# A change to a kernel

A Trainium2 kernel in Tile. Each change is traced through the code before it is run; then its result is given, and at the end why.

## The inputs

From the reference program:

~~~python
kernel_name = 'mk_adj_resnorm_d2_adj_512_c753b2'
def setup_inputs(seed: int = 0):
    np.random.seed(seed)
    _w = jnp.asarray
    def _rec_inputs():
        import jax
        import jax.numpy as jnp
        _gk = jax.random.key(seed)
        x = 7.22e-05 + 1 * jax.random.normal(jax.random.fold_in(_gk, 1), (128, 128, 512), jnp.float32)
        _w = (1.0 + jnp.arange(128, dtype=jnp.float32)) ** -0.5
        _w = _w / _w.mean()
        _pij = jnp.clip(0.03125 * _w[:, None] * _w[None, :], 0.0, 1.0)
        _a = jax.random.uniform(jax.random.fold_in(_gk, 2), (128, 128, 128)) < _pij
        adj = _a.astype(jnp.int32)
        return x, adj
    x, adj = _rec_inputs()
    def _L0_gnn_setup():
        import jax, jax.numpy as jnp
        import numpy as np
        EMBED_DIM = 512
        N_HEADS = 8
        HEAD_DIM = EMBED_DIM // N_HEADS
        NEG_INF = -1000000000.0
        key = jax.random.key(seed)
        ks = jax.random.split(key, 10)
        bs, n_agents = (64, 256)
        inputs = jax.random.normal(ks[0], (bs, n_agents, EMBED_DIM), dtype=jnp.float32)
        adj = jax.random.randint(ks[1], (bs, n_agents, n_agents), 0, 2, dtype=jnp.int32)
        s = 1.0 / np.sqrt(EMBED_DIM)
        Wq = jax.random.normal(ks[2], (EMBED_DIM, EMBED_DIM), dtype=jnp.float32) * s
        Wk = jax.random.normal(ks[3], (EMBED_DIM, EMBED_DIM), dtype=jnp.float32) * s
        Wv = jax.random.normal(ks[4], (EMBED_DIM, EMBED_DIM), dtype=jnp.float32) * s
        Wo = jax.random.normal(ks[5], (EMBED_DIM, EMBED_DIM), dtype=jnp.float32) * s
        bq = jnp.zeros((EMBED_DIM,), jnp.float32)
        bk = jnp.zeros((EMBED_DIM,), jnp.float32)
        bv = jnp.zeros((EMBED_DIM,), jnp.float32)
        bo = jnp.zeros((EMBED_DIM,), jnp.float32)
        return {'inputs': inputs, 'adj': adj, 'Wq': Wq, 'bq': bq, 'Wk': Wk, 'bk': bk, 'Wv': Wv, 'bv': bv, 'Wo': Wo, 'bo': bo}
    _L0_gnn_all = _L0_gnn_setup()
    _L0_gnn_in = {k: v for k, v in _L0_gnn_all.items() if k in ('Wq', 'bq', 'Wk', 'bk', 'Wv', 'bv', 'Wo', 'bo', )}
    del _L0_gnn_all
    def _L1_gnn_setup():
        import jax, jax.numpy as jnp
        import numpy as np
        ALPHA = 0.2
        def _leaky(x):
            return jnp.where(x >= 0, x, ALPHA * x)
        key = jax.random.key(seed)
        k1, k2, k3, k4 = jax.random.split(key, 4)
        B, N, F_in, F_out = (4, 2048, 512, 512)
        h = jax.random.normal(k1, (B, N, F_in), dtype=jnp.float32)
        W = jax.random.normal(k2, (F_in, F_out), dtype=jnp.float32) * 0.05
        a = jax.random.normal(k3, (2 * F_out, 1), dtype=jnp.float32) * 0.05
        adj = jax.random.randint(k4, (B, N, N), 0, 2, dtype=jnp.int32)
        return {'h': h, 'W': W, 'a': a, 'adj': adj}
    _L1_gnn_all = _L1_gnn_setup()
    _L1_gnn_in = {k: v for k, v in _L1_gnn_all.items() if k in ('W', 'a', )}
    del _L1_gnn_all
    return {
        "x": x,
        "adj": adj,
        "L0_gnn_Wq": _L0_gnn_in["Wq"],
        "L0_gnn_bq": _L0_gnn_in["bq"],
        "L0_gnn_Wk": _L0_gnn_in["Wk"],
        "L0_gnn_bk": _L0_gnn_in["bk"],
        "L0_gnn_Wv": _L0_gnn_in["Wv"],
        "L0_gnn_bv": _L0_gnn_in["bv"],
        "L0_gnn_Wo": _L0_gnn_in["Wo"],
        "L0_gnn_bo": _L0_gnn_in["bo"],
        "L1_gnn_W": _L1_gnn_in["W"],
        "L1_gnn_a": _L1_gnn_in["a"],
    }
~~~

## The kernel

This version passes the check below.

~~~python
from contextlib import ExitStack
import concourse.bass as bass
import concourse.tile as tile
from concourse import mybir
from concourse.masks import make_identity
from concourse._compat import with_exitstack
F32 = mybir.dt.float32
BF16 = mybir.dt.bfloat16
I32 = mybir.dt.int32
AF = mybir.ActivationFunctionType
ALU = mybir.AluOpType
AX = mybir.AxisListType
PSUM = bass.MemoryType.PSUM
H = 8
GROUP = 4
CHORES = 2
EPS = 1e-5
ALPHA = 0.2
BIG = -1e30
@with_exitstack
def kernel_body(
    ctx: ExitStack,
    tc: tile.TileContext,
    x: bass.AP,
    adj: bass.AP,
    Wq: bass.AP,
    bq: bass.AP,
    Wk: bass.AP,
    bk: bass.AP,
    Wv: bass.AP,
    bv: bass.AP,
    Wo: bass.AP,
    bo: bass.AP,
    W1: bass.AP,
    a1: bass.AP,
    out: bass.AP,
):
    nc = tc.nc
    B, P, D = x.shape
    assert P == 128 and B % GROUP == 0 and D == 4 * P
    NC = D // P
    HD = D // H
    HALF = D // 2
    QSCALE = 1.0 / float(HD) ** 0.5
    const = ctx.enter_context(tc.tile_pool(name="const", bufs=1))
    big = ctx.enter_context(tc.tile_pool(name="big", bufs=2))
    work = ctx.enter_context(tc.tile_pool(name="work", bufs=1))
    small = ctx.enter_context(tc.tile_pool(name="small", bufs=3))
    dram = ctx.enter_context(tc.tile_pool(name="dram", bufs=3, space=bass.MemoryType.DRAM))
    ps_mm = ctx.enter_context(tc.tile_pool(name="ps_mm", bufs=5, space=PSUM))
    ps_st = ctx.enter_context(tc.tile_pool(name="ps_st", bufs=1, space=PSUM))
    def psum(name):
        return ps_mm.tile([P, D], F32, name=name, tag="mm")
    ident = const.tile([P, P], F32, name="ident")
    make_identity(nc, ident)
    mhalf = const.tile([P, 1], F32, name="mhalf")
    nc.gpsimd.memset(mhalf, -0.5)
    b_rows = small.tile([2 * NC, P], F32, name="b_rows", tag="e", bufs=1)
    b_cols = const.tile([P, 2, NC], F32, name="b_cols")
    def turn_biases():
        p_b = psum("p_b")
        nc.tensor.transpose(p_b[:, : 2 * NC], b_rows, ident[: 2 * NC, : 2 * NC])
        nc.vector.tensor_scalar_mul(b_cols[:, 0, :], p_b[:, :NC], QSCALE)
        nc.vector.tensor_copy(b_cols[:, 1, :], p_b[:, NC : 2 * NC])
    def load_blocks(w, columns, queue, spread_rows=True):
        for o, t in enumerate(columns):
            if spread_rows:
                rows = w.rearrange("(q k c i) (o f) -> o q i k c f", q=4, k=2, c=2, o=2)
                for q in range(4):
                    queue.dma_start(t[32 * q : 32 * q + 32, :, :, :HALF], rows[o, q])
            else:
                rows = w.rearrange("(k c p) (o f) -> o k p c f", k=2, c=2, o=2)
                for k in range(2):
                    queue.dma_start(t[:, k, :, :HALF], rows[o, k])
    PLACE = (0, 1, 3, 6, 2, 5, 4)
    def right_blocks(t):
        return [
            lambda: nc.vector.tensor_sub(t[2], t[2], t[0]),
            lambda: nc.vector.tensor_sub(t[5], t[3], t[2]),
            lambda: nc.vector.tensor_sub(t[4], t[5], t[0]),
            lambda: nc.vector.tensor_sub(t[6], t[1], t[5]),
        ]
    def places(w):
        return [w[:, n] for n in range(7)]
    def columns(w):
        return w[:, 0:2], w[:, 2:4]
    wq = const.tile([P, 7, 2, HALF], F32, name="wq")
    wk = const.tile([P, 7, 2, HALF], F32, name="wk")
    wo = const.tile([P, 7, 2, HALF], F32, name="wo")
    w1 = const.tile([P, 7, 2, HALF + 1], F32, name="w1")
    wv = dram.tile([7, P, 2, HALF], F32, name="wv", bufs=1)
    bias_rows = const.tile([96, D], BF16, name="bias_rows")
    nc.gpsimd.memset(bias_rows, 0.0)
    ones = const.tile([96, P], BF16, name="ones")
    nc.gpsimd.memset(ones, 1.0)
    def load_wv():
        tiles = [big.tile([P, 2, 2, HALF], F32, name="wv_t", tag="v", bufs=3) for _ in range(3)]
        tiles.append(work.tile([P, 2, 2, HALF], F32, name="wv_t", tag="paT"))
        t = [tiles[n // 2][:, n % 2] for n in range(7)]
        load_blocks(Wv, tiles[:2], nc.sync)
        def write(n):
            return lambda: nc.sync.dma_start(wv[n], t[PLACE[n]])
        ops = right_blocks(t)
        return [write(0)] + ops + [write(n) for n in (4, 5, 1, 6, 3, 2)]
    def load_bias():
        bo_b = work.tile([P, D], F32, name="bo_b", tag="y")
        nc.sync.dma_start(bo_b, bo.partition_broadcast(P))
        ops = [lambda: nc.vector.tensor_sub(bo_b[:, HALF:], bo_b[:, HALF:], bo_b[:, :HALF])]
        def part(n):
            def split():
                row = slice(32 * n, 32 * n + 1)
                part = work.tile([P, D], BF16, name="b_part", tag="z")
                nc.vector.tensor_copy(part, bo_b)
                nc.vector.tensor_copy(bias_rows[row, :], part[row, :])
                nc.vector.tensor_sub(bo_b, bo_b, part)
            return split
        return ops + [part(n) for n in range(3)]
    def load_w1():
        load_blocks(W1, columns(w1), nc.sync)
        a_b = work.tile([P, 2, D], F32, name="a_b", tag="x1T")
        nc.sync.dma_start(
            a_b.rearrange("p s f -> p (s f)"),
            a1.rearrange("f o -> (f o)").partition_broadcast(P),
        )
        sums = small.tile([P, 2, 2, 2, 2], F32, name="wa", bufs=1)
        def dots(k, o, c):
            def run():
                for s in range(2):
                    scr = work.tile([P, HALF], F32, name="wa_scr", tag="y")
                    nc.vector.scalar_tensor_tensor(
                        scr,
                        w1[:, 2 * o + k, c, :HALF],
                        1.0,
                        a_b[:, s, o * HALF : (o + 1) * HALF],
                        op0=ALU.mult,
                        op1=ALU.mult,
                        accum_out=sums[:, s, k, o, c : c + 1],
                    )
            return run
        def last_column(k, o):
            def run():
                for c in range(2):
                    nc.vector.tensor_add(
                        w1[:, 2 * o + k, c, HALF:],
                        sums[:, o, k, 0, c : c + 1],
                        sums[:, o, k, 1, c : c + 1],
                    )
            return run
        every = [(k, o) for k in range(2) for o in range(2)]
        ops = [dots(k, o, c) for k, o in every for c in range(2)]
        return ops + [last_column(k, o) for k, o in every] + right_blocks(places(w1))
    X, XT, XS, Q, K, V, MF, PA, OT, X1T, X1, WH, ATT = ({} for _ in range(13))
    def spread(src):
        z = work.tile([P, 4, P], F32, name="xz", bufs=3)
        block = src.rearrange("(a i) (q e) -> q i a e", i=32, q=4)
        for q in range(4):
            nc.sync.dma_start(z[32 * q : 32 * q + 32], block[q])
        return z
    def transpose_blocks(dst, z):
        nc.vector.transpose(
            dst.rearrange("p c (a i) -> p a c i", i=32),
            z.rearrange("p a (c i) -> p a c i", i=32),
        )
    def load_x(b):
        X[b] = spread(x[b])
    def load_residual(b):
        X1[b] = work.tile([P, D], F32, name="x1", bufs=7)
        nc.sync.dma_start(X1[b], x[b])
    def transpose_x(b):
        g, j = divmod(b, GROUP)
        if j == 0:
            XT[g] = big.tile([P, NC, GROUP * P], F32, name="xT")
        transpose_blocks(XT[g][:, :, j * P : (j + 1) * P], X.pop(b))
    def sum_x(g):
        sums = big.tile([P, 3, 2, 2 * P], F32, name="xS")
        XS[g] = left_blocks(XT[g], sums)
    def load_pair(pair, tag):
        z = work.tile([P, 2, 4, P], F32, name="xz2", tag=tag)
        block = x[2 * pair : 2 * pair + 2].rearrange("b (a i) (q e) -> q i (b a) e", i=32, q=4)
        for q in range(4):
            nc.sync.dma_start(
                z[32 * q : 32 * q + 32].rearrange("p b a e -> p (b a) e"), block[q]
            )
        return z
    def left_blocks(xT, sums):
        xt = xT.rearrange("p (i c) (h t) -> p i h c t", i=2, h=2)
        a11, a12, a21, a22 = (xt[:, i, h] for h in range(2) for i in range(2))
        nc.gpsimd.tensor_add(sums[:, 0], a21, a22)
        nc.gpsimd.tensor_sub(sums[:, 1], sums[:, 0], a11)
        nc.gpsimd.tensor_sub(sums[:, 2], a11, a21)
        nc.gpsimd.tensor_sub(a21, a12, sums[:, 1])
        return (a11, a12, a21, a22, sums[:, 0], sums[:, 1], sums[:, 2])
    def strassen(bank, multiply, read, add):
        p, t = {}, {}
        def p1():
            p["y"] = bank("y")
            multiply(p["y"], 0, True)
            t[0] = read("t0", p["y"], 0)
        def p5():
            p["w"] = bank("w")
            multiply(p["w"], 4, True)
        def p6():
            multiply(p["y"], 5, False)
            t[2] = read("t2", p["y"], 1)
        def p2():
            p["x"] = bank("x")
            multiply(p["x"], 1, True)
            add(0, 0, p["x"], t[0])
        def p7():
            multiply(p["y"], 6, False)
            t[3] = read("t3", p["y"], 1)
            add(1, 1, p["w"], t[3])
        def p4():
            multiply(p["y"], 3, False)
            add(1, 0, p["y"], None)
        def p3():
            multiply(p["w"], 2, False)
            add(0, 1, p["w"], t[2])
        return [p1, p5, p6, p2, p7, p4, p3]
    def copy_out(dst, p, o, bias):
        if bias is None:
            nc.scalar.copy(dst, p)
            return
        for m in range(2):
            col = bias[:, 2 * o + m : 2 * o + m + 1]
            nc.scalar.activation(dst[:, m, :], p[:, m, :], AF.Identity, bias=col)
    def group_product(g, turn, weight, out, transposed_out, bias=None):
        def bank(role):
            tag = "abc"[("ywx".index(role) - turn) % 3]
            return ps_st.tile([P, 2, 2 * P], F32, name=f"st_{role}", tag=tag)
        def multiply(p, n, start):
            w, xs = weight(n), XS[g][n]
            for m in range(2):
                cols = slice(m * P, (m + 1) * P)
                for kc in range(2):
                    lhs, rhs = xs[:, kc, cols], w[:, kc, :]
                    if transposed_out:
                        lhs, rhs = w[:, kc, cols], xs[:, kc, :]
                    nc.tensor.matmul(
                        p[:, m, :],
                        lhs,
                        rhs,
                        start=start and m == 0 and kc == 0,
                        stop=True,
                        skip_group_check=True,
                    )
        def read(name, p, o):
            t = work.tile([P, 2, 2 * P], F32, name=f"st_{name}")
            copy_out(t, p, o, bias)
            return t
        def add(h, o, p, t):
            if t is None:
                copy_out(out(h, o), p, o, bias)
            else:
                nc.vector.tensor_add(out(h, o), p, t)
        return strassen(bank, multiply, read, add)
    def products(g):
        for h in range(2):
            Q[g, h] = big.tile([P, NC, HALF], F32, name="qT", bufs=4)
            K[g, h] = big.tile([P, NC, HALF], F32, name="kT", bufs=3)
            V[g, h] = big.tile([P, 2, D], F32, name="v", bufs=3)
        def features_first(dst):
            return lambda h, o: dst[g, h][:, 2 * o : 2 * o + 2, :]
        def tokens_first(dst):
            return lambda h, o: dst[g, h][:, :, o * HALF : (o + 1) * HALF]
        ring, todo = {}, [0, 4, 5, 1, 6, 3, 2]
        def fetch():
            if todo:
                n = todo.pop(0)
                ring[n] = work.tile([P, 2, HALF], F32, name="wv_n", bufs=3)
                nc.sync.dma_start(ring[n], wv[n])
        def fetched(n):
            fetch()
            return ring.pop(n)
        chains = [
            group_product(g, 3 * g, lambda n: wq[:, PLACE[n]], features_first(Q), True, b_cols[:, 0, :]),
            group_product(g, 3 * g + 1, lambda n: wk[:, PLACE[n]], features_first(K), True),
            group_product(g, 3 * g + 2, fetched, tokens_first(V), False),
        ]
        fetch_first = chains[1][0]
        def with_fetch():
            fetch_first()
            fetch()
            fetch()
        chains[1][0] = with_fetch
        order = [chains[0][n] for n in ((0, 3, 1, 2, 4) if g == 0 else range(5))]
        for n in range(2):
            order += [chains[n + 1][0], chains[n][6], chains[n][5]]
            order += chains[n + 1][1:5]
        return order + chains[2][5:]
    def pair_product(xs, w, add, bias=None):
        width = w.shape[-1]
        def multiply(p, n, start):
            if start and bias is not None and n in (0, 4):
                cols = slice(0, HALF) if n == 0 else slice(HALF, D)
                nc.tensor.matmul(
                    p[:, :width], ones, bias[:, cols], start=True, stop=True, skip_group_check=True
                )
                start = False
            for kc in range(2):
                nc.tensor.matmul(
                    p[:, :width],
                    xs[n][:, kc, :],
                    w[:, PLACE[n], kc, :],
                    start=start and kc == 0,
                    stop=True,
                    skip_group_check=True,
                )
        def read_out(name, p, o):
            t = work.tile([P, HALF + 1], F32, name=f"pr_{name}")
            nc.scalar.copy(t[:, :width], p[:, :width])
            return t[:, :width]
        return strassen(
            lambda role: psum(f"p_{role}"),
            multiply,
            read_out,
            lambda h, o, p, t: add(h, o, p[:, :width], t),
        )
    def load_mask(b):
        MF[b] = small.tile([P, P], I32, name="adj", bufs=2)
        nc.sync.dma_start(MF[b], adj[b])
    def mask_float(b):
        a = MF[b]
        MF[b] = small.tile([P, P], F32, name="mf", bufs=9)
        nc.scalar.copy(MF[b], a)
    def mask(b):
        nc.vector.tensor_scalar(MF[b], MF[b], 0.0, BIG, ALU.is_le, ALU.mult)
    class Softmax:
        def __init__(self, b):
            self.b = b
            q, k = (a[b // GROUP, b % GROUP // 2] for a in (Q, K))
            cols = slice(b % 2 * P, (b % 2 + 1) * P)
            self.lg = [psum(f"lg{r}").rearrange("p (c k) -> p c k", c=NC) for r in range(2)]
            for c in range(NC):
                for r in range(2):
                    rows = slice(r * HD, (r + 1) * HD)
                    nc.tensor.matmul(
                        self.lg[r][:, c, :], q[rows, c, cols], k[rows, c, cols], start=True, stop=True
                    )
        def maxima(self):
            self.pa = work.tile([P, 4, H, 32], F32, name="pa")
            by_head = self.pa.rearrange("p b h k -> p h b k")
            mf = MF[self.b].rearrange("p (b k) -> p b k", b=4)
            for r in range(2):
                nc.vector.tensor_add(
                    by_head[:, r * NC : (r + 1) * NC],
                    self.lg[r].rearrange("p c (b k) -> p c b k", b=4),
                    mf.unsqueeze(1).to_broadcast([P, NC, 4, 32]),
                )
            self.nmax = small.tile([P, H], F32, name="nmax")
            nc.vector.tensor_reduce(self.nmax, by_head, AX.XY, ALU.max, negate=True)
            self.sums = small.tile([P, H], F32, name="sums")
            self.rs = small.tile([P, H], F32, name="rs")
        def exp(self, *heads):
            for h in heads:
                nc.scalar.activation(
                    self.pa[:, :, h, :],
                    self.pa[:, :, h, :],
                    AF.Exp,
                    bias=self.nmax[:, h : h + 1],
                    accum_out=self.sums[:, h : h + 1],
                )
        def reciprocals(self, half):
            heads = slice(half * NC, (half + 1) * NC)
            nc.vector.reciprocal(self.rs[:, heads], self.sums[:, heads])
        def divide(self, *heads):
            for h in heads:
                nc.scalar.activation(
                    self.pa[:, :, h, :], self.pa[:, :, h, :], AF.Copy, scale=self.rs[:, h : h + 1]
                )
        def spread(self):
            d = dram.tile([P, 4, H * 32], F32, name="pa_dram")
            nc.sync.dma_start(d, self.pa.rearrange("p b h k -> p b (h k)"))
            self.paz = work.tile([P, 4, H * 32], F32, name="paz")
            block = d.rearrange("(a i) b e -> b i a e", i=32)
            for k in range(4):
                nc.sync.dma_start(self.paz[32 * k : 32 * k + 32], block[k])
        def transpose(self):
            self.paT = work.tile([P, H, P], F32, name="paT")
            nc.vector.transpose(
                self.paT.rearrange("p h (a i) -> p a h i", i=32),
                self.paz.rearrange("p a (h k) -> p a h k", k=32),
            )
    def attend(sm):
        b = sm.b
        v = V[b // GROUP, b % GROUP // 2][:, b % 2, :]
        p = psum("p_oT").rearrange("p (c q) -> p c q", c=NC)
        for c in range(NC):
            for r in range(2):
                h = 2 * c + r
                nc.tensor.matmul(
                    p[r * HD : (r + 1) * HD, c, :],
                    v[:, h * HD : (h + 1) * HD],
                    sm.paT[:, r * NC + c, :],
                    start=True,
                    stop=True,
                )
        pair, h = divmod(b, 2)
        def copy():
            if h == 0:
                OT[pair] = work.tile([P, NC, 2 * P], F32, name="oT")
            for c in range(NC):
                nc.scalar.activation(
                    OT[pair][:, c, h * P : (h + 1) * P],
                    p[:, c, :],
                    AF.Identity,
                    bias=b_cols[:, 1, c : c + 1],
                )
            if h == 1:
                sums = work.tile([P, 3, 2, P], F32, name="oS")
                OT[pair] = left_blocks(OT[pair], sums)
        return copy
    def norm_stats(src):
        st = small.tile([P, 6], F32, name="st")
        nc.vector.bn_stats(st, src)
        mv = small.tile([P, 2], F32, name="mv")
        nc.vector.bn_aggr(mv, st)
        with tc.high_priority(offset=400):
            ve = small.tile([P, 1], F32, name="ve")
            nc.gpsimd.tensor_scalar_add(ve, mv[:, 1:2], EPS)
            rstd = small.tile([P, 1], F32, name="rstd")
            nc.gpsimd.tensor_tensor(rstd, ve, mhalf, ALU.pow)
        return mv[:, 0:1], rstd
    def normalize(dst, stats):
        nc.vector.tensor_scalar(dst, dst, stats[0], stats[1], ALU.subtract, ALU.mult)
    def project_o(pair):
        y = {}
        def residual(b, o, src):
            dst = X1[b][:, o * HALF : (o + 1) * HALF] if o is not None else X1[b]
            nc.vector.scalar_tensor_tensor(dst, src, 0.0, dst, op0=ALU.max, op1=ALU.add)
        stats, d = {}, {}
        def store(h):
            b = 2 * pair + h
            normalize(X1[b], stats[h])
            d[h] = dram.tile([P, D], F32, name="x1_dram")
            nc.sync.dma_start(d[h], X1[b])
        def spread_both():
            store(0)
            for h in (1, 0):
                X[2 * pair + h, 1] = spread(d[h])
        def add(h, o, p, t):
            b = 2 * pair + h
            if h == 0:
                if o == 0:
                    y[0] = work.tile([P, D], F32, name="y")
                nc.vector.tensor_add(y[0][:, o * HALF : (o + 1) * HALF], p, t)
                if o == 1:
                    residual(b, None, y[0])
                    stats[0] = norm_stats(X1[b])
                    store(1)
                    later.append(spread_both)
            elif o == 1:
                nc.vector.tensor_add(t, p, t)
                residual(b, 1, t)
            else:
                residual(b, 0, p)
                stats[1] = norm_stats(X1[b])
        return pair_product(OT.pop(pair), wo, add, bias_rows)
    def transpose_x1(b):
        pair, h = divmod(b, 2)
        if h == 0:
            X1T[pair] = work.tile([P, NC, 2 * P], F32, name="x1T")
        transpose_blocks(X1T[pair][:, :, h * P : (h + 1) * P], X.pop((b, 1)))
        if h == 1:
            sums = work.tile([P, 3, 2, P], F32, name="x1S")
            X1T[pair] = left_blocks(X1T[pair], sums)
    def project_w(pair):
        for h in range(2):
            WH[2 * pair + h] = work.tile([P, 2, HALF + 1], F32, name="wh", bufs=4)
        def add(h, o, p, t):
            dst = WH[2 * pair + h][:, o, :]
            if t is None:
                nc.scalar.copy(dst, p)
            else:
                nc.vector.tensor_add(dst, p, t)
        return pair_product(X1T.pop(pair), w1, add)
    class EdgeSoftmax:
        def __init__(self, b):
            self.b = b
            s = WH[b][:, :, HALF : HALF + 1]
            self.p = psum("p_e").rearrange("p (c k) -> p c k", c=NC)
            nc.tensor.transpose(self.p[:, 0, :], s[:, 0, :].to_broadcast([P, P]), ident)
            nc.tensor.transpose(self.p[:, 1, :], MF.pop(b), ident)
            self.e = small.tile([P, P], F32, name="e", bufs=1)
            nc.scalar.activation(self.e, self.p[:, 0, :], AF.Identity, bias=s[:, 1, :])
        def maxima(self):
            e = self.e
            nc.vector.scalar_tensor_tensor(e, e, ALPHA, e, op0=ALU.mult, op1=ALU.max)
            self.att = small.tile([P, P], F32, name="att", bufs=2)
            nc.vector.tensor_add(self.att, self.p[:, 1, :], e)
            self.nmax = small.tile([P, 1], F32, name="nmax1")
            nc.vector.tensor_reduce(self.nmax, self.att, AX.X, ALU.max, negate=True)
        def exp(self):
            self.total = small.tile([P, 1], F32, name="total")
            nc.scalar.activation(self.att, self.att, AF.Exp, bias=self.nmax, accum_out=self.total)
        def divide(self):
            rt = small.tile([P, 1], F32, name="rt")
            nc.vector.reciprocal(rt, self.total)
            nc.vector.tensor_scalar(self.att, self.att, rt, None, ALU.mult)
    class Finish:
        def __init__(self, edge):
            self.b = edge.b
            p = psum("p_h")
            wh = WH.pop(self.b)[:, :, :HALF]
            nc.tensor.matmul(
                p.rearrange("p (o f) -> p o f", o=2), edge.att, wh, start=True, stop=True
            )
            self.z = work.tile([P, D], F32, name="z")
            nc.scalar.copy(self.z, p)
        def residual(self):
            z = self.z
            nc.vector.scalar_tensor_tensor(z, z, ALPHA, z, op0=ALU.mult, op1=ALU.max)
            nc.vector.tensor_add(z, z, X1.pop(self.b))
        def stats(self):
            self.st = norm_stats(self.z)
        def store(self):
            normalize(self.z, self.st)
            nc.sync.dma_start(out[self.b], self.z)
    def on(b):
        return 0 <= b < B
    engines = {
        mybir.EngineType.PE,
        mybir.EngineType.DVE,
        mybir.EngineType.Activation,
        mybir.EngineType.SP,
        mybir.EngineType.Pool,
    }
    ctx.enter_context(tc.manual_schedule(engines=engines))
    class Nothing:
        def __getattr__(self, name):
            return lambda *args: None
    none = Nothing()
    group_steps = []
    later = []
    chores = []
    sm = fin = none
    x_turns = [(), (7, 8), (8,), (8,)]
    xz = load_pair(0, "pa")
    load_blocks(Wq, columns(wq), nc.scalar)
    nc.scalar.dma_start(b_rows[:NC, :], bq.rearrange("(c p) -> c p", p=P))
    nc.scalar.dma_start(b_rows[NC:, :], bv.rearrange("(c p) -> c p", p=P))
    xz2 = load_pair(1, "paz")
    load_blocks(Wk, columns(wk), nc.sync)
    XT[0] = big.tile([P, NC, GROUP * P], F32, name="xT")
    def transpose_pair(pair, z):
        nc.vector.transpose(
            XT[0][:, :, 2 * pair * P : 2 * (pair + 1) * P].rearrange(
                "p c (b i) -> p b c i", i=32
            ),
            z.rearrange("p b a (c i) -> p (b a) c i", i=32),
        )
    def scale(n):
        nc.vector.tensor_scalar_mul(wq[:, n], wq[:, n], QSCALE)
    wq_sums = right_blocks(places(wq))
    scale(0)
    transpose_pair(0, xz)
    scale(1)
    transpose_pair(1, xz2)
    sum_x(0)
    scale(2)
    wq_sums[0]()
    scale(3)
    for op in wq_sums[1:]:
        op()
    turn_biases()
    load_x(4)
    load_x(5)
    chores += right_blocks(places(wk)) + load_wv()
    for t in range(-3, B + 9):
        pair_steps = []
        if t % GROUP == 1 and on(t + 3):
            group_steps = products((t + 3) // GROUP)
        if t % 2 == 1 and on(t - 3):
            pair_steps = project_o((t - 3) // 2)
        if t % 2 == 0 and on(t - 6):
            pair_steps = project_w((t - 6) // 2)
        def group(n=1):
            for _ in range(min(n, len(group_steps))):
                group_steps.pop(0)()
            for _ in range(min(CHORES, len(chores))):
                chores.pop(0)()
        def pair(n=1):
            for _ in range(min(n, len(pair_steps))):
                pair_steps.pop(0)()
        if on(t + 1):
            load_mask(t + 1)
        if t == -2:
            load_blocks(Wo, columns(wo), nc.sync, spread_rows=False)
            more_chores = right_blocks(places(wo)) + load_bias()
        if t == -1:
            chores += more_chores
            more_chores = load_w1()
        if t == 0:
            chores += more_chores
        last, sm = sm, Softmax(t) if on(t) else none
        while later:
            later.pop(0)()
        sm.maxima()
        group()
        edge = EdgeSoftmax(t - 7) if on(t - 7) else none
        fin.residual()
        if on(t - 2):
            load_residual(t - 2)
        edge.maxima()
        fin.stats()
        if t % GROUP == 0 and on(t + GROUP):
            sum_x(t // GROUP + 1)
        pair()
        sm.exp(0, 1, 2, 3)
        edge.exp()
        pair()
        sm.exp(4, 5)
        last.transpose()
        group()
        sm.reciprocals(0)
        sm.exp(6)
        fin.store()
        pair()
        sm.exp(7)
        edge.divide()
        pair()
        sm.reciprocals(1)
        sm.divide(0, 1, 2, 3)
        group()
        sm.divide(4, 5)
        pair()
        sm.divide(6, 7)
        if on(t + 1):
            mask_float(t + 1)
        copy_o = attend(last) if last is not none else none.copy
        if t % 2 == 0:
            copy_o()
        group()
        sm.spread()
        for b in x_turns[t % GROUP]:
            if on(t + b):
                transpose_x(t + b)
        for b in x_turns[(t + 1) % GROUP]:
            if on(t + 1 + b):
                load_x(t + 1 + b)
        if on(t + 1):
            mask(t + 1)
        pair(2)
        if t % 2 == 1:
            copy_o()
        if t % 2 == 0:
            for b in (t - 4, t - 3):
                if on(b):
                    transpose_x1(b)
        group(21 if t % GROUP == 0 else 1)
        fin = Finish(edge) if edge is not none else none
_INS = [
    "x",
    "adj",
    "L0_gnn_Wq",
    "L0_gnn_bq",
    "L0_gnn_Wk",
    "L0_gnn_bk",
    "L0_gnn_Wv",
    "L0_gnn_bv",
    "L0_gnn_Wo",
    "L0_gnn_bo",
    "L1_gnn_W",
    "L1_gnn_a",
]
def kernel(**inputs):
    import numpy as _np
    import concourse.bacc as _bacc
    from concourse.bass_utils import run_bass_kernel_spmd as _run
    nc = _bacc.Bacc("TRN2", target_bir_lowering=False, num_devices=1)
    arrays, args = {}, []
    for name in _INS:
        a = _np.ascontiguousarray(inputs[name])
        arrays[f"in_{name}_dram"] = a
        args.append(
            nc.dram_tensor(
                f"in_{name}_dram", a.shape, mybir.dt.from_np(a.dtype), kind="ExternalInput"
            ).ap()
        )
    shape = tuple(inputs["x"].shape)
    args.append(nc.dram_tensor("out_0_dram", shape, F32, kind="ExternalOutput").ap())
    with tile.TileContext(nc) as tc:
        kernel_body(tc, *args)
    r = _run(nc, [arrays], core_ids=[0])
    return r.results[0]["out_0_dram"]
~~~

## The check

Each version is built for the chip and then run in the instruction-level simulator with its race detector on. The run must end, and the outputs must be finite and agree with the reference within bounds. A version can fail by a data race, a semaphore race, a deadlock, NaN or inf, wrong values, a read of memory that it has not written, or a refusal by the build. The simulator fills memory that was never written with NaN and refuses most reads of bytes that still belong to an earlier tile. Tile gives a tile its slot at its first write; tiles of one tag take their slots in the order in which the code first writes them, while other ready work may be reordered; a deadlock over slots is found when the kernel is built.

## Change 1, to the kernel above

~~~diff
--- before.py
+++ after.py
@@ -13,7 +13,6 @@
 PSUM = bass.MemoryType.PSUM
 H = 8
 GROUP = 4
-CHORES = 2
 EPS = 1e-5
 ALPHA = 0.2
 BIG = -1e30
@@ -62,8 +61,10 @@
         nc.tensor.transpose(p_b[:, : 2 * NC], b_rows, ident[: 2 * NC, : 2 * NC])
         nc.vector.tensor_scalar_mul(b_cols[:, 0, :], p_b[:, :NC], QSCALE)
         nc.vector.tensor_copy(b_cols[:, 1, :], p_b[:, NC : 2 * NC])
-    def load_blocks(w, columns, queue, spread_rows=True):
+    def load_blocks(w, columns, queue, spread_rows=True, only=None):
         for o, t in enumerate(columns):
+            if only not in (None, o):
+                continue
             if spread_rows:
                 rows = w.rearrange("(q k c i) (o f) -> o q i k c f", q=4, k=2, c=2, o=2)
                 for q in range(4):
@@ -126,7 +127,7 @@
         def dots(k, o, c):
             def run():
                 for s in range(2):
-                    scr = work.tile([P, HALF], F32, name="wa_scr", tag="y")
+                    scr = work.tile([P, HALF], F32, name="wa_scr", tag="x1S")
                     nc.vector.scalar_tensor_tensor(
                         scr,
                         w1[:, 2 * o + k, c, :HALF],
@@ -174,14 +175,6 @@
     def sum_x(g):
         sums = big.tile([P, 3, 2, 2 * P], F32, name="xS")
         XS[g] = left_blocks(XT[g], sums)
-    def load_pair(pair, tag):
-        z = work.tile([P, 2, 4, P], F32, name="xz2", tag=tag)
-        block = x[2 * pair : 2 * pair + 2].rearrange("b (a i) (q e) -> q i (b a) e", i=32, q=4)
-        for q in range(4):
-            nc.sync.dma_start(
-                z[32 * q : 32 * q + 32].rearrange("p b a e -> p (b a) e"), block[q]
-            )
-        return z
     def left_blocks(xT, sums):
         xt = xT.rearrange("p (i c) (h t) -> p i h c t", i=2, h=2)
         a11, a12, a21, a22 = (xt[:, i, h] for h in range(2) for i in range(2))
@@ -269,24 +262,25 @@
                 n = todo.pop(0)
                 ring[n] = work.tile([P, 2, HALF], F32, name="wv_n", bufs=3)
                 nc.sync.dma_start(ring[n], wv[n])
-        def fetched(n):
-            fetch()
-            return ring.pop(n)
         chains = [
             group_product(g, 3 * g, lambda n: wq[:, PLACE[n]], features_first(Q), True, b_cols[:, 0, :]),
             group_product(g, 3 * g + 1, lambda n: wk[:, PLACE[n]], features_first(K), True),
-            group_product(g, 3 * g + 2, fetched, tokens_first(V), False),
+            group_product(g, 3 * g + 2, ring.pop, tokens_first(V), False),
         ]
-        fetch_first = chains[1][0]
-        def with_fetch():
-            fetch_first()
-            fetch()
-            fetch()
-        chains[1][0] = with_fetch
+        def with_fetch(step, n=1):
+            def run():
+                step()
+                for _ in range(n):
+                    fetch()
+            return run
+        chains[1][0] = with_fetch(chains[1][0], 2)
+        chains[2][0] = with_fetch(chains[2][0])
+        chains[1][5] = with_fetch(chains[1][5])
+        for n in (1, 2, 3):
+            chains[2][n] = with_fetch(chains[2][n])
         order = [chains[0][n] for n in ((0, 3, 1, 2, 4) if g == 0 else range(5))]
-        for n in range(2):
-            order += [chains[n + 1][0], chains[n][6], chains[n][5]]
-            order += chains[n + 1][1:5]
+        order += [chains[1][0], *chains[0][5:], *chains[1][1:5]]
+        order += [chains[2][0], chains[1][6], chains[1][5], *chains[2][1:5]]
         return order + chains[2][5:]
     def pair_product(xs, w, add, bias=None):
         width = w.shape[-1]
@@ -533,38 +527,52 @@
     group_steps = []
     later = []
     chores = []
-    sm = fin = none
-    x_turns = [(), (7, 8), (8,), (8,)]
-    xz = load_pair(0, "pa")
-    load_blocks(Wq, columns(wq), nc.scalar)
+    sm = fin = edge = none
+    def x_turns(t):
+        if t < -1:
+            return () if t == -3 else (4, 5, 6)
+        return [b for b in [(), (t + 7, t + 8), (t + 8,), (t + 8,)][t % GROUP] if on(b)]
+    x_rows = [work.tile([P, 2, D], F32, name="x_rows", tag=tag) for tag in ("pa", "paz")]
+    for b in range(GROUP):
+        nc.sync.dma_start(x_rows[b // 2][:, b % 2, :], x[b])
+    load_blocks(Wq, columns(wq), nc.scalar, only=0)
     nc.scalar.dma_start(b_rows[:NC, :], bq.rearrange("(c p) -> c p", p=P))
     nc.scalar.dma_start(b_rows[NC:, :], bv.rearrange("(c p) -> c p", p=P))
-    xz2 = load_pair(1, "paz")
+    load_blocks(Wq, columns(wq), nc.sync, only=1)
     load_blocks(Wk, columns(wk), nc.sync)
     XT[0] = big.tile([P, NC, GROUP * P], F32, name="xT")
-    def transpose_pair(pair, z):
-        nc.vector.transpose(
-            XT[0][:, :, 2 * pair * P : 2 * (pair + 1) * P].rearrange(
-                "p c (b i) -> p b c i", i=32
-            ),
-            z.rearrange("p b a (c i) -> p (b a) c i", i=32),
+    def order_features(b):
+        rows = x_rows[b // 2][:, b % 2, :]
+        turned = work.tile([P, D], F32, name="x_turned", tag="xz", bufs=3)
+        nc.vector.tensor_copy(
+            turned.rearrange("p (c q i) -> p c q i", q=4, c=4),
+            rows.rearrange("p (q c i) -> p c q i", q=4, c=4),
         )
+        return turned
+    def transpose_rows(b, turned, copy):
+        p = psum("p_x").rearrange("p (c k) -> p c k", c=NC)
+        for c in range(NC):
+            nc.tensor.transpose(p[:, c, :], turned[:, c * P : (c + 1) * P], ident)
+        copy(XT[0][:, :, b * P : (b + 1) * P], p)
     def scale(n):
         nc.vector.tensor_scalar_mul(wq[:, n], wq[:, n], QSCALE)
     wq_sums = right_blocks(places(wq))
+    turned = [order_features(b) for b in range(2)]
+    transpose_rows(0, turned[0], nc.vector.tensor_copy)
+    transpose_rows(1, turned[1], nc.scalar.copy)
+    turned.append(order_features(2))
     scale(0)
-    transpose_pair(0, xz)
+    transpose_rows(2, turned[2], nc.scalar.copy)
+    turned.append(order_features(3))
     scale(1)
-    transpose_pair(1, xz2)
+    transpose_rows(3, turned[3], nc.vector.tensor_copy)
+    turn_biases()
     sum_x(0)
     scale(2)
     wq_sums[0]()
     scale(3)
     for op in wq_sums[1:]:
         op()
-    turn_biases()
-    load_x(4)
-    load_x(5)
     chores += right_blocks(places(wk)) + load_wv()
     for t in range(-3, B + 9):
         pair_steps = []
@@ -577,71 +585,90 @@
         def group(n=1):
             for _ in range(min(n, len(group_steps))):
                 group_steps.pop(0)()
-            for _ in range(min(CHORES, len(chores))):
+            for _ in range(min(3 * n if t == -3 else n, len(chores))):
                 chores.pop(0)()
         def pair(n=1):
             for _ in range(min(n, len(pair_steps))):
                 pair_steps.pop(0)()
         if on(t + 1):
             load_mask(t + 1)
-        if t == -2:
+        if t == -1:
             load_blocks(Wo, columns(wo), nc.sync, spread_rows=False)
-            more_chores = right_blocks(places(wo)) + load_bias()
-        if t == -1:
-            chores += more_chores
-            more_chores = load_w1()
-        if t == 0:
-            chores += more_chores
+            late_chores = right_blocks(places(wo)) + load_bias()
+        if t == 1:
+            late_chores = load_w1()
+        if t in (0, 2):
+            chores += late_chores
         last, sm = sm, Softmax(t) if on(t) else none
         while later:
             later.pop(0)()
-        sm.maxima()
-        group()
-        edge = EdgeSoftmax(t - 7) if on(t - 7) else none
-        fin.residual()
-        if on(t - 2):
-            load_residual(t - 2)
-        edge.maxima()
-        fin.stats()
-        if t % GROUP == 0 and on(t + GROUP):
-            sum_x(t // GROUP + 1)
-        pair()
-        sm.exp(0, 1, 2, 3)
-        edge.exp()
-        pair()
-        sm.exp(4, 5)
-        last.transpose()
-        group()
-        sm.reciprocals(0)
-        sm.exp(6)
-        fin.store()
-        pair()
-        sm.exp(7)
-        edge.divide()
-        pair()
-        sm.reciprocals(1)
-        sm.divide(0, 1, 2, 3)
-        group()
-        sm.divide(4, 5)
-        pair()
-        sm.divide(6, 7)
-        if on(t + 1):
-            mask_float(t + 1)
-        copy_o = attend(last) if last is not none else none.copy
-        if t % 2 == 0:
+        if t < 3:
+            sm.maxima()
+            group(2)
+            if on(t - 2):
+                load_residual(t - 2)
+            if t == 0 and on(GROUP):
+                sum_x(1)
+            sm.exp(0, 1, 2, 3)
+            last.transpose()
+            group()
+            sm.reciprocals(0)
+            sm.exp(4, 5, 6, 7)
+            sm.reciprocals(1)
+            sm.divide(0, 1, 2)
+            group()
+            copy_o = attend(last) if last is not none else none.copy
+            sm.divide(3, 4)
             copy_o()
-        group()
+            sm.divide(5, 6, 7)
+            if on(t + 1):
+                mask_float(t + 1)
+        else:
+            sm.maxima()
+            group()
+            edge = EdgeSoftmax(t - 7) if on(t - 7) else none
+            fin.residual()
+            if on(t - 2):
+                load_residual(t - 2)
+            edge.maxima()
+            fin.stats()
+            if t % GROUP == 0 and on(t + GROUP):
+                sum_x(t // GROUP + 1)
+            pair()
+            sm.exp(0, 1, 2, 3)
+            edge.exp()
+            pair()
+            sm.exp(4, 5)
+            last.transpose()
+            group()
+            sm.reciprocals(0)
+            sm.exp(6)
+            fin.store()
+            pair()
+            sm.exp(7)
+            edge.divide()
+            pair()
+            sm.reciprocals(1)
+            sm.divide(0, 1, 2, 3)
+            group()
+            sm.divide(4, 5)
+            pair()
+            sm.divide(6, 7)
+            if on(t + 1):
+                mask_float(t + 1)
+            copy_o = attend(last) if last is not none else none.copy
+            if t % 2 == 0:
+                copy_o()
+            group()
         sm.spread()
-        for b in x_turns[t % GROUP]:
-            if on(t + b):
-                transpose_x(t + b)
-        for b in x_turns[(t + 1) % GROUP]:
-            if on(t + 1 + b):
-                load_x(t + 1 + b)
+        for b in x_turns(t):
+            transpose_x(b)
+        for b in x_turns(t + 1):
+            load_x(b)
         if on(t + 1):
             mask(t + 1)
         pair(2)
-        if t % 2 == 1:
+        if t % 2 == 1 and t >= 3:
             copy_o()
         if t % 2 == 0:
             for b in (t - 4, t - 3):
~~~

### Trace

1. The diff, in order.
- `CHORES` is removed. `load_blocks` gains `only`.
- `wa_scr` moves from tag `y` to tag `x1S`.
- `load_pair` is removed.
- `fetched` is replaced by `ring.pop`, with prefetches wrapped around six steps, and the step order in `products` changes.
- The prologue loads `x_rows` under tags `pa` and `paz`, reorders into tag `xz`, and turns on PE through `ps_mm`. Wq is split over two queues and `turn_biases` moves earlier.
- `x_turns` becomes a function.
- Chores run `3 * n` at t=-3 and `n` elsewhere. The Wo, bias and W1 chores move to later trips.
- Trips with t<3 get their own body.

2. `if only not in (None, o): continue`. With only=0, columns o=0 fill wq places 0 and 1. With only=1, o=1 fills places 2 and 3. The default loads both. `scale(0)` and `scale(1)` read the first half, `scale(2)` and `scale(3)` the second. `wq_sums[0]` needs places 2 and 0, both scaled by then. `wq_sums[1]` needs place 3, scaled just before. Closed.

3. Does the PE path give the same feature order as the old block transpose? Old: `z[32q+i, a, e] = x[32a+i, 128q+e]`, so XT[32q+i, c, token] holds feature 128q+32c+i. New: `turned` is written as `p (c q i)` from rows read as `p (q c i)`, so column 128c+32q+i holds feature 128q+32c+i. Transposing chunk c puts it on partition 32q+i. The same, and it matches the weights' `(q k c i)` rows. All of `turned` is written (4·4·32 = 512).

4. Are the prologue operands legal and in time? `p_x` is [128,4,128] fp32, 2 KiB, one bank. Four fp32 transposes write disjoint columns and none accumulates. By the Trainium skill's PSUM page, a `first_mm` clears written-bits and not data, so packing them in one bank is harmless. `ident` is made earlier. VectorE and ScalarE may read PSUM, and each bank is copied after its four transposes. Four `p_x` plus `p_b` fill the five `mm` slots, and later tiles come after the copies.

5. Tag `xz` has 3 slots. `turned` 0, 1, 2 take them. `turned` 3 takes slot 0 after `transpose_rows(0, ...)` has been issued, so no later instruction holds it. `x_rows` has 2·512·4 = 4096 bytes, equal to `pa` (4·8·32·4). Its last reader, `order_features(3)`, precedes the first `pa` write at t=0.

6. Is every x block loaded and turned once? At t=-3 the trip turns none and loads 4, 5, 6 (three `xz` slots). At t=-2 it turns 4, 5, 6 and loads 7. At t=-1 it turns 7. t=0 loads 8 and 9, t=1 turns them and loads 10, t=2 turns 10 and loads 11. t=119 turns 127. `sum_x(1)` at t=0 follows the turn of 7. XT[2] is first written at t=1 into XT[0]'s slot, whose last reader is group 0's final step at t=0.

7. Group steps: 5 + 7 + 7 + 2 = 21. For t<3 the calls take 2+1+1+1 = 5, and at t=0 the last call takes up to 21. Fifteen are done by the end of t=-1. The order is chain 0's five, K p1, Q p4, Q p3, K p5, p6, p2, p7, then V p1, K p3, K p4. So Q and K are complete before `Softmax(0)`, and V before `attend` at t=1. Group 1 gets 5 each at t=1, 2, 3 (five single calls at t=3) and is complete enough for `Softmax(4)`.

8. Does swapping Q p4 and Q p3 strand a bank? Turn 0 has y=a, w=b, x=c. Turn 1 has y=c, w=a, x=b. Turn 2 has y=b, w=c, x=a. K p1 takes c after Q p2 read it. K p5 takes a after Q p4. K p2 takes b after Q p3. V p1 takes b after K p2, V p5 takes c after K p4, V p2 takes a after K p3. Each accumulation onto y or w comes after the read of its earlier value. `st_t0`, `st_t2` and `st_t3` are rewritten only after the preceding chain's adds.

9. Does `ring.pop` ever miss a key? K p1 fetches 0 and 4. V p1 pops 0 and fetches 5. K p4 fetches 1, into slot 0's place, already read. V p5 pops 4, fetches 6. p6 pops 5, fetches 3. p2 pops 1, fetches 2. p7, p4, p3 pop 6, 3, 2. Seven fetches, never more than three held, each slot's reader issued first.

10. Are `wv` and wk ready? At t=-3 the chores run 6+3+3+3 = 15, which is exactly 4 for wk plus 1+4+6 for wv. Step 6 of the group order, the first fetch, falls in t=-2. So all seven DRAM writes precede the first read, and wk place 2 is updated before K p5. The `v` and `paT` slots are freed before V p2 and the t=1 `last.transpose()`.

11. Late chores. At t=-1 Wo and `bo_b` are loaded. The 4+1+3 = 8 chores run at t=0 as 2+1+1 and then the rest. `project_o(0)` and the first `y` come at t=3, after `bias_rows` is filled and tag `y` freed.

12. Could the W1 chores hold `x1T` or `x1S` too long, giving a cycle on VectorE? There are 16, added at t=2: 5 run at t=2, 5 at t=3, 4 at t=4 before `transpose_x1(0)`. The 8 `dots` end with the third chore of t=3. `a_b` (tag `x1T`) and `wa_scr` (tag `x1S`, 1024 bytes in a 3072-byte slot) therefore have no accessor after the t=4 writes. The last two chores run in t=4's `group(21)`, and w1 is first multiplied at t=6. No cycle.

13. The t<3 body: `edge` and `fin` start as `none`, and `Finish` is guarded by `edge is not none`. `pair` steps do not exist before t=3. `attend(last)` follows `last.transpose()`. `copy_o()` runs once per trip, since the later call requires t>=3. Divide covers 0..2, 3..4, 5..7, with `reciprocals(0)` after heads 0..3 and `reciprocals(1)` after 4..7. At t=3 OT[0] is consumed by seven pair steps before `copy_o` writes OT[1]. `mask_float` stays in both branches and precedes `mask`.

14. Forecast: no fault found. The riskiest new access is `fetch` reading DRAM `wv` and the shared `x1T`/`x1S` slots. The first is closed by `3 * n if t == -3`, which issues all 15 chores, and the second by the eight `dots` ending at t=3. A pass is expected.

Verdict before the run: it passes the check (chance of passing: 91 in 100).

### Result

The version passed the check. It also gave the right result on a Trainium2 chip.

## Why change 1 passed

A near version deadlocked:

~~~text
DeadlockException: Deadlock detected!
Tile wa_scr_794 (needed by I-795, InstTensorScalarPtr from kernel.py::131) is waiting for a slot of tag 'y' of pool 'work' (bufs=1); all of that tag's slots are held by y_778.
Tile oT_861 (needed by I-862, InstActivation from kernel.py::397) is waiting for a slot of tag 'oT' (without tag= or offset=, a tile's tag is its name) of pool 'work' (bufs=1); all of that tag's slots are held by oT_546.
If the tiles on a line above must be live at the same time, raise bufs= for their tag or give some of them another tag.
  line 709, in kernel: with tile.TileContext(nc) as tc:
~~~

From that version to this one:

~~~diff
--- before.py
+++ after.py
@@ -128,5 +128,5 @@
             def run():
                 for s in range(2):
-                    scr = work.tile([P, HALF], F32, name="wa_scr", tag="y")
+                    scr = work.tile([P, HALF], F32, name="wa_scr", tag="x1S")
                     nc.vector.scalar_tensor_tensor(
                         scr,
~~~

The easiest place to break was the scratch tile of the W1 chores. Sixteen chores are queued at t=2: five run there, so the eighth `dots` is the third chore of t=3, issued by the `group()` after `sm.divide(0, 1, 2, 3)`. The fourth `pair()` of that trip has already run `p2`, whose `add` first writes `y[0]`. `y` is last read by `residual(b, None, y[0])` in `p3`, which waits for `pair(2)`.

With `tag="y"`, VectorE meets `wa_scr` between those points, and that tag has one slot. The message says so: `wa_scr_794` waits for tag `y`, held by `y_778`. Likely the `p7` add queued behind it is stuck, so `p3`'s matmuls cannot finish reading `oT_546`, and `oT_861` waits too.

`tag="x1S"` takes the scratch off tag `y` in that interval. Its 1024 bytes fit the 3072-byte slot, and the tag's next user, `transpose_x1` at t=4, comes after the last `dots`. The rule, from the message and the stated slot behaviour: in one engine's issue order, a new tile of a one-slot tag cannot be first written ahead of that engine's last read of the tile holding the slot.

The trace in hindsight. The forecast was right. Step 12 decided it: five `dots` at t=2 and three at t=3 make eight, before the t=4 writes of `x1T` and `x1S`. The recount agrees, as do 15 early chores, 21 group steps and seven fetches. Step 11 placed the first `y` at t=3, but step 12 did not set the `dots` against tag `y`, where the near version stopped. The result settles the doubts on `fetch` of `wv` and on the two shared tags. No step rested on left-out lines.

To carry over. When deferred chores are moved to later trips of a manually scheduled loop, count which chore falls between the first write and last read of each one-slot tag its scratch tile shares.
